# Layer-0 edge aggregation: interleaving the split-and-spread work with the duplicate-detection groups on VectorE, ScalarE and TensorE

A Trainium2 kernel in raw Bass, reviewed for correctness before it was run.

## The reference

~~~python
import numpy as np
import jax
import jax.numpy as jnp
def _softmax(x, axis=-1):
    return jax.nn.softmax(x, axis=axis)
def _gelu(x):
    return jax.nn.gelu(x, approximate=True)
def _silu(x):
    return jax.nn.silu(x)
def _sigmoid(x):
    return jax.nn.sigmoid(x)
def _layernorm(x, axis=-1, eps=1e-05):
    m = jnp.mean(x, axis=axis, keepdims=True)
    v = jnp.var(x, axis=axis, keepdims=True)
    return (x - m) / jnp.sqrt(v + eps)
def _scatter_add(tgt, idx, src, axis=0):
    return tgt.at[idx].add(src)
def _segment_sum(src, seg, n):
    return jax.ops.segment_sum(src, seg, n)
kernel_name = 'mk_gnn_preln_d4_gnn_r8_92187a'
def setup_inputs(seed: int=0):
    np.random.seed(seed)
    _w = jnp.asarray
    def _rec_inputs():
        import jax
        import jax.numpy as jnp
        _gk = jax.random.key(seed)
        x = -0.000202 + 1 * jax.random.normal(jax.random.fold_in(_gk, 1), (6250, 64), jnp.float32)
        _s = jax.random.randint(jax.random.fold_in(_gk, 2), (100000,), 0, 6250, jnp.int32)
        _d = jax.random.randint(jax.random.fold_in(_gk, 3), (100000,), 0, 6250, jnp.int32)
        _loop = jnp.arange(6250, dtype=jnp.int32)
        src = jnp.concatenate([_s, _d, _loop])
        dst = jnp.concatenate([_d, _s, _loop])
        _o = jnp.argsort(dst, stable=True)
        src = src[_o]
        dst = dst[_o]
        edge_attr_48 = 5.93493e-05 + 1.00006 * jax.random.normal(jax.random.fold_in(_gk, 12), (206250, 48), jnp.float32)
        edge_type_3 = jax.random.randint(jax.random.fold_in(_gk, 14), (206250,), 0, 3, jnp.int32)
        return (x, src, dst, edge_attr_48, edge_type_3)
    x, src, dst, edge_attr_48, edge_type_3 = _rec_inputs()
    def _L0_gnn_setup():
        import jax, jax.numpy as jnp
        import numpy as np
        N_NODES = 12500
        N_EDGES = 200000
        NODE_IN = 64
        EDGE_OUT = 48
        HIDDEN = 256
        NODE_OUT = 64
        def scatter_mean(src, index, dim_size):
            s = jax.ops.segment_sum(src, index, num_segments=dim_size)
            cnt = jax.ops.segment_sum(jnp.ones((src.shape[0],), src.dtype), index, num_segments=dim_size)
            return s / jnp.maximum(cnt, 1.0)[:, None]
        key = jax.random.key(seed)
        ks = jax.random.split(key, 8)
        x = jax.random.normal(ks[0], (N_NODES, NODE_IN), dtype=jnp.float32)
        edge_index = jax.random.randint(ks[1], (2, N_EDGES), 0, N_NODES, dtype=jnp.int64)
        edge_attr = jax.random.normal(ks[2], (N_EDGES, EDGE_OUT), dtype=jnp.float32)
        u = jax.random.normal(ks[3], (1, 16), dtype=jnp.float32)
        batch = jnp.zeros((N_NODES,), dtype=jnp.int64)
        fan1 = NODE_IN + EDGE_OUT
        W1 = jax.random.uniform(ks[4], (fan1, HIDDEN), minval=-1.0, maxval=1.0) / np.sqrt(fan1)
        b1 = jax.random.uniform(ks[5], (HIDDEN,), minval=-1.0, maxval=1.0) / np.sqrt(fan1)
        W2 = jax.random.uniform(ks[6], (HIDDEN, NODE_OUT), minval=-1.0, maxval=1.0) / np.sqrt(HIDDEN)
        b2 = jax.random.uniform(ks[7], (NODE_OUT,), minval=-1.0, maxval=1.0) / np.sqrt(HIDDEN)
        return {'x': x, 'edge_index': edge_index, 'edge_attr': edge_attr, 'u': u, 'batch': batch, 'W1': W1, 'b1': b1, 'W2': W2, 'b2': b2}
    _L0_gnn_all = _L0_gnn_setup()
    _L0_gnn_in = {k: v for k, v in _L0_gnn_all.items() if k in ('u', 'W1', 'b1', 'W2', 'b2')}
    del _L0_gnn_all
    def _L1_gnn_setup():
        import jax, jax.numpy as jnp
        import numpy as np
        N_NODES = 12500
        key = jax.random.key(seed)
        k1, k2, k3 = jax.random.split(key, 3)
        x = jax.random.normal(k1, (N_NODES, 64), dtype=jnp.float32)
        edge_index = jax.random.randint(k2, (2, 156250), 0, N_NODES, dtype=jnp.int64)
        W = jax.random.normal(k3, (128, 64), dtype=jnp.float32) * (1.0 / np.sqrt(128.0))
        b = jnp.zeros((64,), dtype=jnp.float32)
        return {'x': x, 'edge_index': edge_index, 'W': W, 'b': b}
    _L1_gnn_all = _L1_gnn_setup()
    _L1_gnn_in = {k: v for k, v in _L1_gnn_all.items() if k in ('W', 'b')}
    del _L1_gnn_all
    def _L2_gnn_setup():
        import jax, jax.numpy as jnp
        import numpy as np
        N, E, D, H = (6250, 62500, 64, 8)
        LN_EPS = 1e-05
        SM_EPS = 1e-16
        SLOPE = 0.2
        def layer_norm(x, g, b):
            mu = jnp.mean(x, axis=-1, keepdims=True)
            var = jnp.mean((x - mu) ** 2, axis=-1, keepdims=True)
            return (x - mu) * jax.lax.rsqrt(var + LN_EPS) * g + b
        key = jax.random.key(seed)
        ks = jax.random.split(key, 12)
        glorot = lambda k, shape: jax.random.normal(k, shape, jnp.float32) * np.sqrt(2.0 / (shape[0] + shape[-1]))
        return {'x': jax.random.normal(ks[0], (N, D), jnp.float32), 'edge_index': jax.random.randint(ks[1], (2, E), 0, N, jnp.int64), 'W_att': glorot(ks[2], (D, H * D)), 'att_src': glorot(ks[3], (H, D)), 'att_dst': glorot(ks[4], (H, D)), 'bias_att': jnp.zeros((D,), jnp.float32), 'W1': glorot(ks[5], (D, 2 * D)), 'b1': jnp.zeros((2 * D,), jnp.float32), 'W2': glorot(ks[6], (2 * D, D)), 'b2': jnp.zeros((D,), jnp.float32), 'ln1_g': jnp.ones((D,), jnp.float32), 'ln1_b': jnp.zeros((D,), jnp.float32), 'ln2_g': jnp.ones((D,), jnp.float32), 'ln2_b': jnp.zeros((D,), jnp.float32)}
    _L2_gnn_all = _L2_gnn_setup()
    _L2_gnn_in = {k: v for k, v in _L2_gnn_all.items() if k in ('W_att', 'att_src', 'att_dst', 'bias_att', 'W1', 'b1', 'W2', 'b2', 'ln1_g', 'ln1_b', 'ln2_g', 'ln2_b')}
    del _L2_gnn_all
    def _L3_gnn_setup():
        import jax, jax.numpy as jnp
        import numpy as np
        N_NODES = 12500
        N_EDGES = 125000
        IN_DIM = 64
        OUT_DIM = 64
        NUM_REL = 3
        key = jax.random.key(seed)
        ks = jax.random.split(key, 6)
        x = jax.random.normal(ks[0], (N_NODES, IN_DIM), dtype=jnp.float32)
        edge_index = jax.random.randint(ks[1], (2, N_EDGES), 0, N_NODES, dtype=jnp.int64)
        edge_type = jax.random.randint(ks[2], (N_EDGES,), 0, NUM_REL, dtype=jnp.int64)
        scale = 1.0 / np.sqrt(IN_DIM)
        W_rel = jax.random.uniform(ks[3], (NUM_REL, OUT_DIM, IN_DIM), dtype=jnp.float32, minval=-scale, maxval=scale)
        W_self = jax.random.uniform(ks[4], (OUT_DIM, IN_DIM), dtype=jnp.float32, minval=-scale, maxval=scale)
        b_self = jax.random.uniform(ks[5], (OUT_DIM,), dtype=jnp.float32, minval=-scale, maxval=scale)
        return {'x': x, 'edge_index': edge_index, 'edge_type': edge_type, 'W_rel': W_rel, 'W_self': W_self, 'b_self': b_self}
    _L3_gnn_all = _L3_gnn_setup()
    _L3_gnn_in = {k: v for k, v in _L3_gnn_all.items() if k in ('W_rel', 'W_self', 'b_self')}
    del _L3_gnn_all
    return {'x': x, 'src': src, 'dst': dst, 'edge_attr_48': edge_attr_48, 'edge_type_3': edge_type_3, 'L0_gnn_u': _L0_gnn_in['u'], 'L0_gnn_W1': _L0_gnn_in['W1'], 'L0_gnn_b1': _L0_gnn_in['b1'], 'L0_gnn_W2': _L0_gnn_in['W2'], 'L0_gnn_b2': _L0_gnn_in['b2'], 'L1_gnn_W': _L1_gnn_in['W'], 'L1_gnn_b': _L1_gnn_in['b'], 'L2_gnn_W_att': _L2_gnn_in['W_att'], 'L2_gnn_att_src': _L2_gnn_in['att_src'], 'L2_gnn_att_dst': _L2_gnn_in['att_dst'], 'L2_gnn_bias_att': _L2_gnn_in['bias_att'], 'L2_gnn_W1': _L2_gnn_in['W1'], 'L2_gnn_b1': _L2_gnn_in['b1'], 'L2_gnn_W2': _L2_gnn_in['W2'], 'L2_gnn_b2': _L2_gnn_in['b2'], 'L2_gnn_ln1_g': _L2_gnn_in['ln1_g'], 'L2_gnn_ln1_b': _L2_gnn_in['ln1_b'], 'L2_gnn_ln2_g': _L2_gnn_in['ln2_g'], 'L2_gnn_ln2_b': _L2_gnn_in['ln2_b'], 'L3_gnn_W_rel': _L3_gnn_in['W_rel'], 'L3_gnn_W_self': _L3_gnn_in['W_self'], 'L3_gnn_b_self': _L3_gnn_in['b_self']}
def reference(x, src, dst, edge_attr_48, edge_type_3, L0_gnn_u, L0_gnn_W1, L0_gnn_b1, L0_gnn_W2, L0_gnn_b2, L1_gnn_W, L1_gnn_b, L2_gnn_W_att, L2_gnn_att_src, L2_gnn_att_dst, L2_gnn_bias_att, L2_gnn_W1, L2_gnn_b1, L2_gnn_W2, L2_gnn_b2, L2_gnn_ln1_g, L2_gnn_ln1_b, L2_gnn_ln2_g, L2_gnn_ln2_b, L3_gnn_W_rel, L3_gnn_W_self, L3_gnn_b_self):
    import jax
    import jax.numpy as jnp
    def _L0_gnn_ref(x, edge_index, edge_attr, u, batch, W1, b1, W2, b2):
        import jax, jax.numpy as jnp
        import numpy as np
        N_NODES = 12500
        N_EDGES = 200000
        NODE_IN = 64
        EDGE_OUT = 48
        HIDDEN = 256
        NODE_OUT = 64
        def scatter_mean(src, index, dim_size):
            s = jax.ops.segment_sum(src, index, num_segments=dim_size)
            cnt = jax.ops.segment_sum(jnp.ones((src.shape[0],), src.dtype), index, num_segments=dim_size)
            return s / jnp.maximum(cnt, 1.0)[:, None]
        edge_attr_agg = scatter_mean(edge_attr, edge_index[0], x.shape[0])
        combined = jnp.concatenate([x, edge_attr_agg], axis=1)
        h = jax.nn.relu(combined @ W1 + b1)
        return h @ W2 + b2
    def _L1_gnn_ref(x, edge_index, W, b):
        import jax, jax.numpy as jnp
        import numpy as np
        N_NODES = 12500
        n = x.shape[0]
        row, col = (edge_index[0], edge_index[1])
        neigh = jax.ops.segment_sum(x[row], col, num_segments=n)
        count = jax.ops.segment_sum(jnp.ones_like(col, dtype=x.dtype), col, num_segments=n)
        count = jnp.where(count == 0, jnp.asarray(1.0, x.dtype), count)
        neigh = neigh / count[:, None]
        x_aggr = jnp.concatenate([x, neigh], axis=-1)
        out = x_aggr @ W + b
        return jax.nn.relu(out)
    def _L2_gnn_ref(x, edge_index, W_att, att_src, att_dst, bias_att, W1, b1, W2, b2, ln1_g, ln1_b, ln2_g, ln2_b):
        import jax, jax.numpy as jnp
        import numpy as np
        N, E, D, H = (6250, 62500, 64, 8)
        LN_EPS = 1e-05
        SM_EPS = 1e-16
        SLOPE = 0.2
        def layer_norm(x, g, b):
            mu = jnp.mean(x, axis=-1, keepdims=True)
            var = jnp.mean((x - mu) ** 2, axis=-1, keepdims=True)
            return (x - mu) * jax.lax.rsqrt(var + LN_EPS) * g + b
        n = x.shape[0]
        h = (x @ W_att).reshape(n, H, D)
        a_src = jnp.einsum('nhc,hc->nh', h, att_src)
        a_dst = jnp.einsum('nhc,hc->nh', h, att_dst)
        loops = jnp.arange(n, dtype=edge_index.dtype)
        src = jnp.concatenate([edge_index[0], loops])
        dst = jnp.concatenate([edge_index[1], loops])
        e = a_src[src] + a_dst[dst]
        e = jnp.where(e > 0, e, SLOPE * e)
        m = jax.ops.segment_max(e, dst, num_segments=n)
        e = jnp.exp(e - m[dst])
        s = jax.ops.segment_sum(e, dst, num_segments=n)
        alpha = e / (s[dst] + SM_EPS)
        msg = alpha[:, :, None] * h[src]
        out = jax.ops.segment_sum(msg, dst, num_segments=n)
        att_out = out.mean(axis=1) + bias_att
        x1 = layer_norm(att_out + x, ln1_g, ln1_b)
        ff = jax.nn.relu(x1 @ W1 + b1) @ W2 + b2
        return layer_norm(ff + x1, ln2_g, ln2_b)
    def _L3_gnn_ref(x, edge_index, edge_type, W_rel, W_self, b_self):
        import jax, jax.numpy as jnp
        import numpy as np
        N_NODES = 12500
        N_EDGES = 125000
        IN_DIM = 64
        OUT_DIM = 64
        NUM_REL = 3
        out = x @ W_self.T + b_self
        src = x[edge_index[0]]
        msg = jnp.zeros((src.shape[0], W_rel.shape[1]), dtype=x.dtype)
        for r in range(W_rel.shape[0]):
            msg = msg + jnp.where((edge_type == r)[:, None], src @ W_rel[r].T, 0.0)
        out = out.at[edge_index[1]].add(msg)
        return jax.nn.relu(out)
    edge_index = jnp.stack([src, dst])
    batch0 = jnp.zeros((6250,), jnp.int32)
    h = jnp.maximum(_layernorm(x, axis=-1), 0.0)
    x = x + _L0_gnn_ref(h, edge_index, edge_attr_48, L0_gnn_u, batch0, L0_gnn_W1, L0_gnn_b1, L0_gnn_W2, L0_gnn_b2)
    h = jnp.maximum(_layernorm(x, axis=-1), 0.0)
    x = x + _L1_gnn_ref(h, edge_index, L1_gnn_W, L1_gnn_b)
    h = jnp.maximum(_layernorm(x, axis=-1), 0.0)
    x = x + _L2_gnn_ref(h, edge_index, L2_gnn_W_att, L2_gnn_att_src, L2_gnn_att_dst, L2_gnn_bias_att, L2_gnn_W1, L2_gnn_b1, L2_gnn_W2, L2_gnn_b2, L2_gnn_ln1_g, L2_gnn_ln1_b, L2_gnn_ln2_g, L2_gnn_ln2_b)
    h = jnp.maximum(_layernorm(x, axis=-1), 0.0)
    x = x + _L3_gnn_ref(h, edge_index, edge_type_3, L3_gnn_W_rel, L3_gnn_W_self, L3_gnn_b_self)
    return x
_drawn_inputs = setup_inputs
def setup_inputs(seed=0):
    import zlib
    import numpy as np
    out = dict(_drawn_inputs(seed))
    spreads = {'L1_gnn_b': (0.0, 0.1),
     'L2_gnn_bias_att': (0.0, 0.1),
     'L2_gnn_b1': (0.0, 0.331),
     'L2_gnn_b2': (0.0, 0.1),
     'L2_gnn_ln1_g': (1.0, 0.2),
     'L2_gnn_ln1_b': (0.0, 0.1),
     'L2_gnn_ln2_g': (1.0, 0.2),
     'L2_gnn_ln2_b': (0.0, 0.1)}
    factors = {'edge_attr_48': 3.158,
     'L2_gnn_att_src': 8.0,
     'L2_gnn_att_dst': 8.0,
     'L3_gnn_b_self': 3.989}
    for name, (base, spread) in spreads.items():
        noise = np.random.default_rng([zlib.crc32(name.encode()), seed]).standard_normal(out[name].shape)
        drawn = base * np.exp(spread * noise) if base else spread * noise
        out[name] = jnp.asarray(drawn.astype(out[name].dtype))
    for name, factor in factors.items():
        out[name] = (out[name] * factor).astype(out[name].dtype)
    return out
~~~

## The kernel before

This version passed the check below.

Parts that the change does not touch are left out, as marked.

~~~python
import concourse.bass as bass
from concourse import mybir
from contextlib import ExitStack
f32, i32, bf16 = mybir.dt.float32, mybir.dt.int32, mybir.dt.bfloat16
ALU = mybir.AluOpType
ACT = mybir.ActivationFunctionType
X = mybir.AxisListType.X
P = 128
D = 64
FE = 48
HEADS = 8
HD = HEADS * D
HALF = 26
NACC = 4
JB = 7
BD = 16
GROUP = 4
QUAD = 8
RING = 6
SPLITS = 3
WORDS = SPLITS * HEADS // 2
ROW = D + 1 + WORDS
KEPT = D + 2
BIG = 1e30
BN = 4
HOTS = 4
HS = 20
NZ = HALF - HS
ZB = 10
LN_EPS = 1e-5
# ... lines 31 to 33 left out
class Chain:
    KINDS = ("c", "hw", "sw") + tuple(f"side{n}{t}" for n in range(4) for t in ("", "hw"))
    UNIT = {k: 1 if k == "c" or k[-1].isdigit() else 16 for k in KINDS}
# ... lines 37 to 39 left out
    def prepare(self):
        used = {s[2] for s in self.steps} | ({"c", "pace"} if self.loops else set())
        self.sem = {k: self.ctx.enter_context(self.nc.semaphore(f"{self.name}_{k}")) for k in sorted(used)}
# ... lines 43 to 102 left out
def build(nc, x, src, dst, edge_attr, edge_type, w0a, b0a, w0b, b0b, w1, b1, watt, att_s, att_d, batt, wf1, bf1, wf2,
          bf2, g1, be1, g2, be2, w3, b3, out):
    N, E = x.shape[0], src.shape[0]
    T = -(-E // (P * 2 * HALF)) * 2 * HALF
    EP = P * T
    J = -(-(N + 1) // (P * JB)) * JB
    NP = P * J
    HI = NP // P
    TF = E // P
    REST = E - TF * P
    DUMP = NP
    TAILE = E - (P - 1) * T
    PN, TAILN = N // J, N - N // J * J
    NB = NP // BD
    NQ = -(-(EP // P + NB) // (QUAD * RING)) * RING
    KP = NQ * QUAD
    KW = -(-KP // P)
    BP = NB // 4
    NH = BD * HEADS
    KW4 = -(-(EP // P + NP // BN) // P)
    KP4 = KW4 * P
    HB = HI * BN
    HP = P // 2
    assert TF == T - 1 and 0 < REST < P and 0 < TAILE <= T and HI <= P and PN == P - 1 and 0 < TAILN < J
    def dram(name, shape, dt=f32):
        return nc.dram_tensor(name, shape, dt).ap()
# ... lines 129 to 149 left out
    with top:
        def sb(name, shape, dt=f32, ctx=top):
            return ctx.enter_context(nc.sbuf_tensor(name, shape, dt))
        def sem(name, into=None):
            if into is None:
                return top.enter_context(nc.semaphore(name))
            into.append(nc.alloc_semaphore(name))
# ... lines 157 to 160 left out
        banks = top.enter_context(nc.psum_tensor("banks", [P, 8, 512], f32))
# ... lines 162 to 182 left out
        def normalise(ch, dst_t, src_t, tmp, relu=True, gain=None, shift=None):
            full = [P, J, D]
            s3, q3 = st[:, :].unsqueeze(2), st2[:, :].unsqueeze(2)
            V = "vector"
# ... lines 187 to 316 left out
        V = "vector"
# ... lines 318 to 335 left out
        GROUPS = [(r, min(r + 4, HS)) for r in range(0, HS, 4)]
        NG = len(GROUPS)
        assert NG % 2 and 2 * HS % NACC == 0 and NZ % 2 == 0
        W0 = FE + 1
        ZA = -(-J // ZB)
        ZW = [min(ZB, J - a * ZB) * W0 for a in range(ZA)]
        HAT = ps[ZA - 1][:, 448:448 + HI]
# ... lines 343 to 499 left out
        with ExitStack() as ctx:
# ... lines 501 to 509 left out
            ohhi = [sb(f"onehot_hi{h}", [P, HALF, HI], bf16, ctx) for h in range(2)]
            dig = [sb(f"src_digits{h}", [P, NZ, ZA + 1], f32, ctx) for h in range(2)]
            LOOPS = T // (2 * HALF)
            room = [part[:, :, :].rearrange("p j f -> p (j f)"), both[:, :, :].rearrange("p j f -> p (j f)")]
# ... lines 514 to 520 left out
            place0 = [borrow(0, ZA * P, bf16).rearrange("p (a c) -> p a c", c=P) for k in range(2)]
            left0 = [borrow(0, NZ * W0).rearrange("p (r f) -> p r f", f=W0) for n in range(2)]
            high0 = [borrow(0, NZ * W0, bf16).rearrange("p (r f) -> p r f", f=W0) for n in range(2)]
            HH = 2 * LOOPS
            digs = borrow(1, (HH + 1) * NZ * (ZA + 1))
            dig_v = digs[:, 0:HH * NZ * (ZA + 1)].rearrange("p (h r c) -> p h r c", r=NZ, c=ZA + 1)
            dig_i = borrow(1, HH * NZ, i32).rearrange("p (h r) -> p h r", r=NZ)
            dig_p, dig_j, dig_a = (borrow(1, HH * NZ).rearrange("p (h r) -> p h r", r=NZ) for n in range(3))
            src_z = src0f[:, 0:T].rearrange("p (h r) -> p h r", r=HALF)[:, :, HS:HALF]
            s_attr = [sem(f"l0_attr{h}") for h in range(2)]
            s_stage, s_psrc, s_eq, s_sum, s_val, s_hot, s_hist, s_dup, s_tgt, s_vfree, s_acc = (
                sem(f"l0_{n}") for n in ("staged", "src_rows", "equal", "summed", "values", "onehots", "hist",
                                         "dup", "targets", "val_free", "pace"))
            s_high, s_left, s_spread, s_z, s_dig, s_digits = (
                sem(f"l0_{n}") for n in ("high_parts", "rests", "spread", "z_added", "digits_staged", "digits"))
            s_add = [sem(f"l0_acc{k}") for k in range(NACC)]
            s_init, s_tail, s_pack = sem("l0_init"), sem("l0_tail"), sem("l0_packed")
            attr_v = edge_attr[0:P * TF, :].rearrange("(p t) f -> p t f", t=TF)
            with nc.Block() as block:
# ... lines 540 to 542 left out
                        e.wait_ge(s_pack, i * 2 + h + 1)
                        t0 = (i * 2 + h) * HALF
                        if last:
                            e.dma_start(attr[h][:, HALF - 1, :], zero[:, 0:FE]).then_inc(s_tail, 16)
                            e.wait_ge(s_tail, 16)
                            e.dma_start(attr[h][0:REST, HALF - 1, :], edge_attr[P * TF:E, :]).then_inc(s_tail, 16)
                            e.wait_ge(s_tail, 32)
                            e.dma_start(attr[h][:, 0:HALF - 1, :], attr_v[:, t0:TF, :]).then_inc(s_attr[h], 16)
                        else:
                            e.dma_start(attr[h][:, :, :], attr_v[:, bass.ds(t0, HALF), :]).then_inc(s_attr[h], 16)
                    if LOOPS > 1:
                        with e.Fori(0, LOOPS - 1) as i:
                            load(i, 0)
                            load(i, 1)
                    load(LOOPS - 1, 0)
                    load(LOOPS - 1, 1, last=True)
                    tail0.run("sync", e)
                @block.tensor
                def _(e):
                    e.sem_inc(s_sum, 2 * NG + 1)
                    e.sem_inc(s_z, 2)
                    e.sem_inc(s_hist, 1)
                    e.wait_ge(s_init, 1)
                    for a in range(ZA):
                        e.matmul(ps[a][:, :], ident[:, :], zero[:, 0:512], start=True, stop=False)
                    def counts(h):
                        for r in range(HALF):
                            last = e.matmul(HAT, ohlo[h][:, r, :], ohhi[h][:, r, :], start=False, stop=False)
                        last.then_inc(s_hist, 1)
                    with e.Fori(0, LOOPS) as i:
                        for h in range(2):
                            hh = i * 2 + h
                            e.wait_ge(s_stage, hh + 1)
                            def rows(k):
                                lo, hi = GROUPS[k]
                                e.wait_ge(s_eq, hh * NG + k + 2)
                                for r in range(lo, hi):
                                    last = e.transpose(ps[5][:, (r - lo) * P:(r - lo + 1) * P],
                                                       bc(sfs[h][:, r:r + 1], [P, P]), ident[:, :])
                                last.then_inc(s_psrc, 1)
                            def sums(k):
                                lo, hi = GROUPS[k]
                                e.wait_ge(s_eq, hh * NG + k + 3)
                                e.wait_ge(s_val, hh * NG + k + 2)
                                if k == 0:
                                    e.wait_ge(s_pack, hh + 3)
                                for r in range(lo, hi):
                                    o = ps[6][:, (r - lo) * D:(r - lo + 1) * D]
                                    same_src = eq[(h + k) % 2][:, r - lo, :]
                                    last = e.matmul(o[:, 0:FE + 1], same_src, pack[h][:, r, :], start=True, stop=True)
                                last.then_inc(s_sum, 1)
                            def z_add(m):
                                e.wait_ge(s_spread, hh * NZ + m + 2)
                                for a in range(ZA):
                                    for n in range(SPLITS):
                                        last = e.matmul(ps[a][:, 0:ZW[a]], place0[m % 2][:, a, :],
                                                        spread0[m % 2][n].rearrange("p b f -> p (b f)")[:, 0:ZW[a]],
                                                        start=False, stop=False)
                                last.then_inc(s_z, 1)
                            rows(0)
                            for k in range(1, NG):
                                rows(k)
                                sums(k - 1)
                            e.wait_ge(s_hot, hh + 1)
                            counts(1 - h)
                            sums(NG - 1)
                            for m in range(NZ):
                                z_add(m)
                    e.wait_ge(s_hot, HH + 1)
                    counts(1)
                    for a in range(ZA):
                        last = e.matmul(ps[a][:, :], ident[:, :], zero[:, 0:512], start=False, stop=True)
                    last.then_inc(s_hist, 1)
                    tail0.run("tensor", e)
                @block.vector
                def _(e):
                    e.tensor_copy(ps[7][:, 0:P], iota[:, :])
                    e.memset(digs[:, HH * NZ * (ZA + 1):(HH + 1) * NZ * (ZA + 1)], 0.0)
                    e.memset(ohlo[1][:, :, :], 0.0)
                    e.memset(ohhi[1][:, :, :], 0.0)
                    for h in range(2):
                        e.memset(val[h][:, :, FE + 1:D], 0.0)
                        last = e.memset(pack[h][:, :, FE:FE + 1], 1.0)
                    last.then_inc(s_init, 1)
                    e.sem_inc(s_eq, 2)
                    e.sem_inc(s_hot, 1)
                    e.sem_inc(s_left, 2)
                    e.sem_inc(s_spread, 1)
                    e.wait_ge(s_init, 1)
                    e.tensor_scalar(dig_i, src_z, 21400.0, None, ALU.mult).then_inc(s_digits, 1)
                    e.wait_ge(s_digits, 1)
                    e.tensor_scalar(dig_i, dig_i, 20, None, ALU.logical_shift_right).then_inc(s_digits, 1)
                    e.wait_ge(s_digits, 2)
                    e.tensor_copy(dig_p, dig_i).then_inc(s_digits, 1)
                    e.wait_ge(s_digits, 3)
                    e.scalar_tensor_tensor(dig_j, dig_p, -float(J), src_z, ALU.mult, ALU.add).then_inc(s_digits, 1)
                    e.wait_ge(s_digits, 4)
                    e.tensor_scalar(dig_i, dig_j, 6554.0, None, ALU.mult).then_inc(s_digits, 1)
                    e.wait_ge(s_digits, 5)
                    e.tensor_scalar(dig_i, dig_i, 16, None, ALU.logical_shift_right).then_inc(s_digits, 1)
                    e.wait_ge(s_digits, 6)
                    e.tensor_copy(dig_a, dig_i).then_inc(s_digits, 1)
                    e.tensor_scalar(dig_p, dig_p, 1.0, None, ALU.add).then_inc(s_digits, 1)
                    e.wait_ge(s_digits, 8)
                    for a in range(ZA):
                        e.scalar_tensor_tensor(dig_v[:, :, :, a], dig_a, float(a), dig_p, ALU.is_equal, ALU.mult)
                    e.scalar_tensor_tensor(dig_v[:, :, :, ZA], dig_a, -float(ZB), dig_j, ALU.mult, ALU.add)\
                     .then_inc(s_digits, 1)
                    e.wait_ge(s_digits, 9)
                    e.tensor_scalar(dig_v[:, :, :, 0:ZA].rearrange("p h r c -> p (h r) c"),
                                    dig_v[:, :, :, 0:ZA].rearrange("p h r c -> p (h r) c"), -1.0, None, ALU.add)\
                     .then_inc(s_digits, 1)
                    def rest_one(hh, h):
                        e.wait_ge(s_high, 2 * hh + 1)
                        e.tensor_tensor(left0[0], pack[h][:, HS:HALF, :], high0[0], ALU.subtract).then_inc(s_left, 1)
                    def rest_two(hh, h):
                        e.wait_ge(s_high, 2 * hh + 2)
                        e.wait_ge(s_left, 2 * hh + 3)
                        e.tensor_tensor(left0[1], left0[0], high0[1], ALU.subtract).then_inc(s_left, 1)
                    def spread(hh, h, m):
                        if m == 0:
                            e.wait_ge(s_dig, hh + 1)
                            e.wait_ge(s_left, 2 * hh + 4)
                        e.wait_ge(s_z, hh * NZ + m + 1)
                        e.tensor_tensor(place0[m % 2], bc(ps[7][:, 0:P].unsqueeze(1), [P, ZA, P]),
                                        bc(dig[h][:, m, 0:ZA].unsqueeze(2), [P, ZA, P]), ALU.is_equal)
                        for n, t in enumerate((pack[h][:, HS + m, :], left0[0][:, m, :], left0[1][:, m, :])):
                            last = e.scalar_tensor_tensor(spread0[m % 2][n], bc(ps[7][:, 0:ZB].unsqueeze(2), [P, ZB, W0]),
                                                          dig[h][:, m, ZA:ZA + 1], bc(t.unsqueeze(1), [P, ZB, W0]),
                                                          ALU.is_equal, ALU.mult)
                        last.then_inc(s_spread, 1)
                    with e.Fori(0, LOOPS) as i:
                        for h in range(2):
                            hh = i * 2 + h
                            t0 = hh * HALF
                            e.wait_ge(s_stage, hh + 1)
                            for k, (lo, hi) in enumerate(GROUPS):
                                G, n, m = hh * NG + k, hi - lo, (h + k) % 2
                                e.wait_ge(s_psrc, G + 1)
                                e.wait_ge(s_sum, G + 2 * NG)
                                e.wait_ge(s_eq, G + 1)
                                for r in range(lo, hi):
                                    e.scalar_tensor_tensor(scr[4 * m + r - lo][:, :], ps[5][:, (r - lo) * P:(r - lo + 1) * P],
                                                           sfs[h][:, r:r + 1], lower[:, :], ALU.is_equal, ALU.mult,
                                                           accum_out=dups[h][:, r:r + 1])
                                e.tensor_tensor(eq[m][:, 0:n, :], ps[5][:, 0:n * P].rearrange("p (r j) -> p r j", j=P),
                                                bc(sfs[h][:, lo:hi].unsqueeze(2), [P, n, P]), ALU.is_equal)\
                                 .then_inc(s_eq, 1)
                                if k == 1:
                                    rest_one(hh, h)
                                if k == 2:
                                    rest_two(hh, h)
                            e.wait_ge(s_eq, (hh + 1) * NG + 2)
                            e.tensor_scalar(dups[h][:, :], dups[h][:, :], 0.0, None, ALU.is_equal).then_inc(s_dup, 1)
                            e.wait_ge(s_dup, hh * 3 + 1)
                            e.scalar_tensor_tensor(tgt[:, :], sfs[h][:, :], dumprow[:, 0:1], dups[h][:, :],
                                                   ALU.subtract, ALU.mult).then_inc(s_dup, 1)
                            e.wait_ge(s_dup, hh * 3 + 2)
                            e.tensor_scalar(tgt[:, :], tgt[:, :], dumprow[:, 0:1], None, ALU.add).then_inc(s_dup, 1)
                            e.wait_ge(s_dup, hh * 3 + 3)
                            e.wait_ge(s_vfree, hh + 1)
                            e.tensor_copy(idx[h][:, 0:HS], tgt[:, :]).then_inc(s_tgt, 1)
                            for m in range(NZ):
                                spread(hh, h, m)
                            e.wait_ge(s_hist, hh + 1)
                            e.tensor_tensor(ohlo[h][:, :, :], bc(ps[7][:, 0:P].unsqueeze(1), [P, HALF, P]),
                                            bc(dlo[:, bass.ds(t0, HALF)].unsqueeze(2), [P, HALF, P]), ALU.is_equal)
                            e.tensor_tensor(ohhi[h][:, :, :], bc(ps[7][:, 0:HI].unsqueeze(1), [P, HALF, HI]),
                                            bc(dhi[:, bass.ds(t0, HALF)].unsqueeze(2), [P, HALF, HI]),
                                            ALU.is_equal).then_inc(s_hot, 1)
                    e.wait_ge(s_hist, 2 * LOOPS + 3)
                    e.wait_ge(s_z, HH * NZ + 2)
                    e.wait_ge(s_dig, HH + 1)
                    tail0.run("vector", e)
                @block.scalar
                def _(e):
                    e.wait_ge(s_init, 1)
                    e.sem_inc(s_val, 2)
                    e.sem_inc(s_pack, 2)
                    e.copy(sfs[0][:, :], src0f[:, 0:HS]).then_inc(s_stage, 1)
                    def digits_of(hh, h):
                        e.wait_ge(s_spread, hh * NZ + 1)
                        e.copy(dig[1 - h][:, :, :], digs[:, bass.ds((hh + 1) * NZ * (ZA + 1), NZ * (ZA + 1))]
                               .rearrange("p (r c) -> p r c", c=ZA + 1)).then_inc(s_dig, 1)
                    e.wait_ge(s_digits, 10)
                    e.copy(dig[0][:, :, :], digs[:, 0:NZ * (ZA + 1)].rearrange("p (r c) -> p r c", c=ZA + 1)).then_inc(s_dig, 1)
                    with e.Fori(0, LOOPS) as i:
                        for h in range(2):
                            hh = i * 2 + h
                            e.wait_ge(s_tgt, hh + 2)
                            e.copy(sfs[1 - h][:, :], src0f[:, bass.ds((hh + 1) * HALF, HS)]).then_inc(s_stage, 1)
                            e.wait_ge(s_attr[h], (i + 1) * 16)
                            e.copy(pack[h][:, :, 0:FE], attr[h][:, :, :]).then_inc(s_pack, 1)
                            e.wait_ge(s_pack, hh + 3)
                            e.wait_ge(s_left, 2 * hh + 1)
                            e.copy(high0[0], pack[h][:, HS:HALF, :]).then_inc(s_high, 1)
                            e.wait_ge(s_vfree, hh + 1)
                            for k, (lo, hi) in enumerate(GROUPS):
                                n = hi - lo
                                e.wait_ge(s_sum, hh * NG + k + 1 + 2 * NG + 1)
                                e.copy(val[h][:, lo:hi, 0:FE + 1],
                                       ps[6][:, 0:n * D].rearrange("p (u f) -> p u f", f=D)[:, :, 0:FE + 1])\
                                 .then_inc(s_val, 1)
                                if k == 0:
                                    e.wait_ge(s_left, 2 * hh + 3)
                                    e.copy(high0[1], left0[0]).then_inc(s_high, 1)
                                if k == 1:
                                    digits_of(hh, h)
                    tail0.run("scalar", e)
                @block.gpsimd
                def _(e):
                    e.sem_inc(s_vfree, 1)
                    e.sem_inc(s_tgt, 2)
                    for k in range(NACC):
                        e.dma_start(acc_d[k][0:1, :], zero[0:1, 0:D]).then_inc(s_add[k], 16)
                    with e.Fori(0, LOOPS) as i:
                        for h in range(2):
                            hh = i * 2 + h
                            e.wait_ge(s_tgt, hh + 3)
                            e.wait_ge(s_val, (hh + 1) * NG + 2)
                            for r in range(HS):
                                q, k = divmod(h * HS + r, NACC)
                                e.wait_ge(s_add[k], (i * (2 * HS // NACC) + q) * 16 + 16)
                                e.sem_inc(s_acc, 1)
                                e.indirect_dma_start(acc_d[k], bass.IndirectOffsetOnAxis(ap=idx[h][:, r:r + 1], axis=0),
                                                     val[h][:, r, :], None, compute_op=ALU.add).then_inc(s_add[k], 16)
                                if r == NACC - 1:
                                    e.sem_inc(s_vfree, 1)
                    for k in range(NACC):
                        e.wait_ge(s_add[k], 16 * (LOOPS * (2 * HS // NACC) + 1))
        src_w4, dst_w4 = srcs[:, 0:KP4].bitcast(i32), digits[:, 0:KP4].bitcast(i32)
        retired4 = []
        s_win4 = [sem(f"quad_windows{w}", retired4) for w in range(KW4 // 5)]
        with ExitStack() as ctx:
            agg = sb("agg", [P, J, D], f32, ctx)
            w0a_s = sb("w0a", [D + FE, 256], f32, ctx)
            w0b_s = sb("w0b", [P, 2, D], f32, ctx)
            b0a_s = sb("b0a", [P, 2], f32, ctx)
            b0b_s = sb("b0b", [P, D], f32, ctx)
            V = "vector"
            ch = chain("nodes0")
            more = [part] + [sb(f"accumulator{k}", [P, J, D], f32, ctx) for k in range(2, NACC)]
            ch.add("sync", lambda e, i: [
                e.dma_start(t[:, :, :], per_node(acc_d[k][0:NP, :])) for k, t in enumerate([agg] + more)] + [
                e.dma_start(w0a_s[:, :], w0a),
                e.dma_start(w0b_s[:, :, :], w0b.rearrange("(c p) n -> p c n", p=P)),
                e.dma_start(b0a_s[:, :], b0a), e.dma_start(b0b_s[:, :], b0b.partition_broadcast(P))], "hw", NACC + 4)
            def windows(e, i):
                for w in range(KW4):
                    for t, d in ((src_w4, srcp_d), (dst_w4, dstp_d)):
                        e.indirect_dma_start(t[:, w * P:(w + 1) * P], None, d.rearrange("(a b) -> a b", b=P),
                                             bass.IndirectOffsetOnAxis(ap=first4_i[:, w:w + 1], axis=1))\
                         .then_inc(s_win4[w // 5], 16)
            ch.beside("gpsimd", windows)
            for t in more:
                ch.add(V, lambda e, i, t=t: e.tensor_tensor(agg[:, :, :], agg[:, :, :], t[:, :, :], ALU.add))
            ch.add(V, lambda e, i: e.tensor_tensor(agg[:, :, 0:FE], agg[:, :, 0:FE], both[:, :, D:D + FE], ALU.add))
            ch.add(V, lambda e, i: e.tensor_tensor(cntz[:, :], cntz[:, :], agg[:, :, FE], ALU.add))
            ch.add(V, lambda e, i: e.tensor_scalar(st[:, :], cntz[:, :], 1.0, None, ALU.max))
            ch.add(V, lambda e, i: e.reciprocal(st[:, :], st[:, :]))
            ch.add(V, lambda e, i: e.tensor_tensor(both[:, :, D:D + FE], agg[:, :, 0:FE],
                                                   bc(st[:, :].unsqueeze(2), [P, J, FE]), ALU.mult))
            ch.add(V, lambda e, i: e.tensor_tensor(xs[:, :, :], xs[:, :, :], bc(b0b_s[:, :].unsqueeze(1), [P, J, D]),
                                                   ALU.add))
            def mlp0(lp, k, lo, n, pb):
                step = sb(f"both_step{k}", [P, n, D + FE], f32, ctx)
                ct = sb(f"both_t{k}", [D + FE, n * P], f32, ctx)
                ht = sb(f"hidden_t{k}", [P, 2, n * P], f32, ctx)
                lp.add(V, lambda e, i: e.tensor_copy(step[:, :, :], both[:, bass.ds(i * JB + lo, n), :]))
                lp.add("tensor", transposes(step, D + FE, n, pb[0]))
                lp.add("scalar", lambda e, i: e.copy(ct[:, :], pb[0][0:D + FE, 0:n * P]))
                def up(e, i):
                    for c in range(2):
# ... lines 816 to 840 left out
        def edge_pass(name, table, index, gbuf):
            LP = T // (2 * HALF)
# ... lines 843 to 845 left out
            with nc.Block() as block:
                @block.scalar
                def _(e):
                    with e.Fori(0, LP) as i:
                        for h in range(2):
                            hh = i * 2 + h
                            e.wait_ge(s_run, hh + 1)
                            e.copy(idx[h][:, :], index[:, bass.ds(hh * HALF, HALF)])
                            e.copy(mask[h][:, :], same[:, bass.ds(hh * HALF, HALF)]).then_inc(s_idx, 1)
                @block.gpsimd
                def _(e):
# ... lines 857 to 919 left out
        with ExitStack() as ctx:
            NT = 2 * KW4
            NQD = HP // 4
            MM = 2 * HI
            CHUNK = [m * MM // (NQD - 1) for m in range(NQD)]
# ... lines 925 to 958 left out
            with nc.Block() as block:
# ... lines 960 to 1058 left out
                def _(e):
                    e.sem_inc(s_evac, 2)
                    e.sem_inc(s_postc, 1)
                    def codes(i, s, w):
                        e.wait_ge(s_wt, w + 2)
                        e.copy(code[s][:, :, :], ps[7][:, 0:2 * P].rearrange("p (c k) -> p c k", c=2)
                               [:, :, s * HP:(s + 1) * HP]).then_inc(s_code, 1)
                    def turn(e, i, s):
                        if real(i, s, 0):
                            for q in range(NQD):
# ... lines 1069 to 1072 left out
                                if q == 0 and real(i, s, 2):
                                    e.wait_ge(s_prod, 2 * i + s - 1)
                                e.copy(table[s][:, 4 * q:4 * q + 4, :].rearrange("p (a b) c -> p a (b c)", a=2),
                                       banks[:, q % 2 * 2:q % 2 * 2 + 2, 0:2 * HB]).then_inc(s_evac, 1)
                                if q == 2 and s == 0:
# ... lines 1078 to 1084 left out
                    def post(i, s):
                        e.wait_ge(s_post, 2 * i + s + 1)
                        e.wait_ge(s_st4[s], 16 * i)
                        e.copy(outs[s][0:HP, :], ps[6][0:HP, 0:BN * D]).then_inc(s_postc, 1)
                    codes(0, 0, 0)
                    for s in range(2):
# ... lines 1091 to 1167 left out
        with ExitStack() as ctx:
# ... lines 1169 to 1180 left out
            def dense1(lp, k, lo, n, pb):
# ... lines 1182 to 1189 left out
                lp.add("tensor", transposes(pair, 2 * D, n, pb[0]))
                lp.add("scalar", lambda e, i: e.copy(pt[:, :], pb[0][:, 0:n * P]))
                def product(e, i):
                    for j in range(n):
# ... lines 1194 to 1224 left out
        with ExitStack() as ctx:
# ... lines 1226 to 1254 left out
            ROWS = [s * HEADS for s in range(SPLITS)] + [SPLITS * HEADS, SPLITS * HEADS + 4]
# ... lines 1256 to 1259 left out
            TG = [(j, min(j + 4, J)) for j in range(0, J, 4)]
            LB = 512 // (2 * HEADS)
# ... lines 1262 to 1277 left out
            with nc.Block() as block:
# ... lines 1279 to 1366 left out
                def _(e):
                    e.copy(pk[:, :, 0:D], hs[:, :, :]).then_inc(s_pk, 1)
                    for k, (lo, hi) in enumerate(TG):
                        e.wait_ge(s_tr, k + 1)
                        if k > 1:
                            e.wait_ge(s_log2, k - 1)
                        e.copy(ht[k % 2][:, 0:(hi - lo) * P], ps[2 + k % 2][0:D, 0:(hi - lo) * P]).then_inc(s_ht, 1)
                    e.wait_ge(s_fresh, 2)
                    for w in range(KW):
                        e.wait_ge(s_lt, w + 1)
                        e.copy(att_dst[:, w * P:(w + 1) * P], ps[2 + w % 2][:, 0:P]).then_inc(s_lout, 1)
                        e.copy(self_logit[:, w * P:(w + 1) * P], ps[2 + w % 2][:, P:2 * P]).then_inc(s_lout, 1)
                @block.vector
                def _(e):
# ... lines 1381 to 1481 left out
        ROUNDS = NQ // RING
        HALFQ = QUAD // GROUP
        W1 = D + 1
        with ExitStack() as ctx:
# ... lines 1486 to 1505 left out
            SMALL = 9
# ... lines 1507 to 1523 left out
            with nc.Block() as block:
# ... lines 1525 to 1537 left out
                def _(e):
# ... lines 1539 to 1543 left out
                    def slot(i, u):
                        j = i * RING + u
                        if not isinstance(i, int) or i:
                            e.wait_ge(s_got[u], i * 16 * QUAD)
                        e.copy(slots[u][:, :], slot_src[:, bass.ds(j * QUAD, QUAD)]).then_inc(s_slot, 1)
                    def logit_tags(i, u):
                        j = i * RING + u
                        e.wait_ge(s_got[u], i * 16 * QUAD + 16 * QUAD)
                        e.wait_ge(s_tag, j + 1)
                        e.copy(tags[u % 2][:, :, 0:SPLITS * HEADS], rows[u][:, :, D + 1:ROW].bitcast(bf16)).then_inc(s_as, 1)
                    def tags_out(i, u):
                        j = i * RING + u
                        e.wait_ge(s_tag, j + 3)
                        e.wait_ge(s_y, j + 1)
                        e.copy(tagt[u % 2][:, :, :],
                               ps[0].bitcast(bf16)[:, 0:HALFQ * P].rearrange("p (h a) -> p h a", a=P)).then_inc(s_tagc, 1)
                    def exps(i, u):
# ... lines 1561 to 1567 left out
                    def prob_out(i, u):
                        j = i * RING + u
                        e.wait_ge(s_turn, j + 3)
                        e.wait_ge(s_sum, j + RING - 1)
                        e.copy(prob[u % 2][:, :, :], t8).then_inc(s_prob, 1)
                    def parts(i, u):
                        j = i * RING + u
                        e.wait_ge(s_sum, j + RING + 1)
                        e.wait_ge(s_run, j + 1)
                        e.copy(part[u % 2][:, :, 1:1 + QUAD].rearrange("p f (b r) -> p f b r", r=GROUP),
                               banks[:, 5:7, 0:GROUP * W1].rearrange("p b (r f) -> p f b r", f=W1)).then_inc(s_part, 1)
                    def run_out(i, u):
                        j = i * RING + u
                        e.wait_ge(s_run, j + 3)
                        e.wait_ge(s_kept[u], i * 16 + 16)
                        e.copy(kept[u][:, :, 0:W1], acc[u % 2][:, :, 1:1 + QUAD].rearrange("p f r -> p r f")).then_inc(s_out, 1)
                    def turn(i, u):
                        if real(i, u):
# ... lines 1586 to 1604 left out
                def _(e):
# ... lines 1606 to 1609 left out
                    def turn_tags(i, u):
# ... lines 1611 to 1618 left out
                        last.then_inc(s_tag, 1)
                    def spread(i, u):
                        j = i * RING + u
                        e.wait_ge(s_tagc, j + 2)
# ... lines 1623 to 1644 left out
                    def turn(i, u):
                        if real(i, u):
                            spread(i, u)
                        if real(*at(i, u, 1)):
                            turn_tags(*at(i, u, 1))
# ... lines 1650 to 1761 left out
        with ExitStack() as ctx:
            UD = 4
            UH = UD * HEADS
            UNITS = [(g, q) for g in range(4) for q in range(BD // UD)]
            NU = len(UNITS)
            GR = 4
# ... lines 1768 to 1786 left out
            with nc.Block() as block:
# ... lines 1788 to 1867 left out
                def _(e):
# ... lines 1869 to 1872 left out
                    for v, (g, q) in enumerate(UNITS):
                        if v + 1 < NU:
                            exp(v + 1)
                        for d in range(UD):
                            e.wait_ge(s_t, UD * v + d + 1)
                            if v > 1:
                                e.wait_ge(s_proj, v - 1)
                            e.copy(turned[v % 2][:, d, :], ps[d][:, 0:HEADS // 2 * BP]).then_inc(s_tc, 1)
                        e.wait_ge(s_proj, v + 1)
                        n0 = g * BD + q * UD
                        e.copy(attn[0:BP, n0:n0 + UD, :], ps[4 + v % 2][0:BP, 0:UD * D].rearrange("p (d f) -> p d f", f=D))\
                         .then_inc(s_out, 1)
                @block.tensor
# ... lines 1886 to 1906 left out
        with ExitStack() as ctx:
# ... lines 1908 to 1930 left out
            def ffn(lp, k, lo, n, pb):
# ... lines 1932 to 1936 left out
                lp.add("tensor", transposes(step, D, n, pb[0]))
                lp.add("scalar", lambda e, i: e.copy(xt[:, :], pb[0][0:D, 0:n * P]))
                lp.add("tensor", lambda e, i: e.matmul(pb[1][:, 0:n * P], wf1_s[:, :], xt[:, :], start=True, stop=True))
                lp.add("scalar", lambda e, i: e.activation(hid[:, :], pb[1][:, 0:n * P], ACT.Relu, bias=bf1_s[:, 0:1]))
# ... lines 1941 to 1957 left out
        with ExitStack() as ctx:
# ... lines 1959 to 1964 left out
            def relations(lp, k, lo, n, pb):
# ... lines 1966 to 1969 left out
                lp.add("tensor", transposes(step, D, n, pb[0]))
                lp.add("scalar", lambda e, i: e.copy(ht[:, :], pb[0][0:D, 0:n * P]))
                def relate(e, i):
                    for j in range(n):
# ... lines 1974 to 1977 left out
                def evacuate(e, i):
                    e.wait_ge(s_rel[k], i * 48 + 48)
                    for j in range(n):
                        o = pb[1 + j // 2][:, (j % 2) * 256:(j % 2) * 256 + 192].rearrange("p (r f) -> p r f", f=D)
                        last = e.copy(rel[:, :, j, :], o)
                    return last
                lp.add("scalar", evacuate)
# ... lines 1985 to 2013 left out
def kernel(**inputs):
# ... lines 2015 to 2032 left out
    for name, a in given.items():
        a = _np.ascontiguousarray(a)
        arrays[f"in_{name}"] = a
        args.append(nc.dram_tensor(f"in_{name}", a.shape, mybir.dt.from_np(a.dtype), kind="ExternalInput").ap())
    args.append(nc.dram_tensor("out", g["x"].shape, f32, kind="ExternalOutput").ap())
# ... lines 2038 to 2041 left out
~~~

## The change

In each half-step, 20 of the 26 edge columns go through duplicate detection and scatter-add DMA, while the other 6 (`NZ`) are split into three bf16 parts, spread, and added into PSUM by matmul. The change moves the splitting (`rest_one`, `rest_two`, `high0`) to the head of the half-step and issues spreads 0 to 3 between the five groups. TensorE gets z_adds 0 to 2 between its `rows` and `sums`, and the remainder runs after the groups as before. The aim is to fill the gaps in which VectorE and TensorE wait on each other, with unchanged arithmetic.

~~~diff
--- before.py
+++ after.py
@@ -602,12 +602,14 @@
                             rows(0)
                             for k in range(1, NG):
                                 rows(k)
                                 sums(k - 1)
+                                if k > 1:
+                                    z_add(k - 2)
                             e.wait_ge(s_hot, hh + 1)
                             counts(1 - h)
                             sums(NG - 1)
-                            for m in range(NZ):
+                            for m in range(NG - 2, NZ):
                                 z_add(m)
                     e.wait_ge(s_hot, HH + 1)
                     counts(1)
                     for a in range(ZA):
@@ -675,8 +677,9 @@
                         for h in range(2):
                             hh = i * 2 + h
                             t0 = hh * HALF
                             e.wait_ge(s_stage, hh + 1)
+                            rest_one(hh, h)
                             for k, (lo, hi) in enumerate(GROUPS):
                                 G, n, m = hh * NG + k, hi - lo, (h + k) % 2
                                 e.wait_ge(s_psrc, G + 1)
                                 e.wait_ge(s_sum, G + 2 * NG)
@@ -687,12 +690,12 @@
                                                            accum_out=dups[h][:, r:r + 1])
                                 e.tensor_tensor(eq[m][:, 0:n, :], ps[5][:, 0:n * P].rearrange("p (r j) -> p r j", j=P),
                                                 bc(sfs[h][:, lo:hi].unsqueeze(2), [P, n, P]), ALU.is_equal)\
                                  .then_inc(s_eq, 1)
-                                if k == 1:
-                                    rest_one(hh, h)
-                                if k == 2:
+                                if k == 0:
                                     rest_two(hh, h)
+                                if k < NG - 1:
+                                    spread(hh, h, k)
                             e.wait_ge(s_eq, (hh + 1) * NG + 2)
                             e.tensor_scalar(dups[h][:, :], dups[h][:, :], 0.0, None, ALU.is_equal).then_inc(s_dup, 1)
                             e.wait_ge(s_dup, hh * 3 + 1)
                             e.scalar_tensor_tensor(tgt[:, :], sfs[h][:, :], dumprow[:, 0:1], dups[h][:, :],
@@ -701,9 +704,9 @@
                             e.tensor_scalar(tgt[:, :], tgt[:, :], dumprow[:, 0:1], None, ALU.add).then_inc(s_dup, 1)
                             e.wait_ge(s_dup, hh * 3 + 3)
                             e.wait_ge(s_vfree, hh + 1)
                             e.tensor_copy(idx[h][:, 0:HS], tgt[:, :]).then_inc(s_tgt, 1)
-                            for m in range(NZ):
+                            for m in range(NG - 1, NZ):
                                 spread(hh, h, m)
                             e.wait_ge(s_hist, hh + 1)
                             e.tensor_tensor(ohlo[h][:, :, :], bc(ps[7][:, 0:P].unsqueeze(1), [P, HALF, P]),
                                             bc(dlo[:, bass.ds(t0, HALF)].unsqueeze(2), [P, HALF, P]), ALU.is_equal)
@@ -735,18 +738,17 @@
                             e.copy(pack[h][:, :, 0:FE], attr[h][:, :, :]).then_inc(s_pack, 1)
                             e.wait_ge(s_pack, hh + 3)
                             e.wait_ge(s_left, 2 * hh + 1)
                             e.copy(high0[0], pack[h][:, HS:HALF, :]).then_inc(s_high, 1)
+                            e.wait_ge(s_left, 2 * hh + 3)
+                            e.copy(high0[1], left0[0]).then_inc(s_high, 1)
                             e.wait_ge(s_vfree, hh + 1)
                             for k, (lo, hi) in enumerate(GROUPS):
                                 n = hi - lo
                                 e.wait_ge(s_sum, hh * NG + k + 1 + 2 * NG + 1)
                                 e.copy(val[h][:, lo:hi, 0:FE + 1],
                                        ps[6][:, 0:n * D].rearrange("p (u f) -> p u f", f=D)[:, :, 0:FE + 1])\
                                  .then_inc(s_val, 1)
-                                if k == 0:
-                                    e.wait_ge(s_left, 2 * hh + 3)
-                                    e.copy(high0[1], left0[0]).then_inc(s_high, 1)
                                 if k == 1:
                                     digits_of(hh, h)
                     tail0.run("scalar", e)
                 @block.gpsimd
~~~

## The check

The check is the build for the chip, then a run in the instruction-level simulator with its race detector on. The run must end, and the outputs must be finite and agree with the reference within bounds. The ways it can end:

A. it passes
B. a data race: two accesses to the same memory (SBUF, PSUM or DRAM) that nothing orders, a PSUM bank conflict among them
C. a semaphore race: a wait that different increments can meet, or an increment or clear that is not ordered with a wait and can change what the wait sees
D. deadlock or hang: instructions wait on each other for ever, whether the build finds the cycle, the simulator stops, or the run times out
E. NaN or inf turns up in an output or on the way
F. wrong values: finite, but they differ from the reference by more than the check allows
G. a read of memory that was never written or still holds another tile's data, or an access out of bounds
H. the build refuses the kernel: no space, an operand or instruction that the hardware rules do not allow, or a check of the builder such as low-precision accumulation
I. the chip stops the program with an error

## The review, before the run

Sizes: `HS` = 20 gives `NG` = 5 groups. `NZ` = 6, J = 49, `ZA` = 5, T = 1612, `LOOPS` = 31, `HH` = 62.

**Coverage.** TensorE runs `z_add(k - 2)` for k = 2..4, which is 0, 1, 2, then `range(NG - 2, NZ)`, which is 3, 4, 5. VectorE spreads 0..3 inside the groups, then `range(NG - 1, NZ)`, which is 4, 5. Each index occurs once and in ascending order on both engines. `s_spread` and `s_z` therefore keep their numbering, and the final `wait_ge(s_z, HH * NZ + 2)` is still exact.

**Double buffers `place0`, `spread0`.** With Z = hh·6 + m, a spread waits `s_z` ≥ Z + 1. After the initial 2, that means z_add Z−2 is done. `z_add` waits `s_spread` ≥ Z + 2, which means spread Z is done. Six is even, so parity holds across half-steps. Safe.

**Deadlock, one half-step.**
- `rest_one` needs `s_high` ≥ 2hh+1. ScalarE gives this after finishing hh−1 and copying `pack`. That needs `sums(4)` of hh−1, whose inputs VectorE has already produced.
- `high0[1]` needs `s_left` ≥ 2hh+3, which `rest_one` gives. `rest_two` follows group 0.
- `spread(0)` needs `s_dig` ≥ hh+1, set in ScalarE's previous half-step. Spreads 0 and 1 need z_adds 4 and 5 of hh−1.
- `spread(2)` needs `z_add(0)`, behind `rows(2)` and `sums(1)`. `sums(1)` needs the first `val` copy, which needs `s_vfree` ≥ hh+1 from GPSIMD's previous half-step. Nothing there waits on `spread(2)`.
- `spread(3)` needs `z_add(1)`, behind `rows(3)` and `sums(2)`. `spread(4)` needs `z_add(2)`, behind `sums(3)` and ahead of the `s_hot` wait.
- `spread(5)` needs `z_add(3)`, behind `counts` and `sums(4)`. `s_hot` ≥ hh+1 is the previous half-step's one-hots. No cycle.

**Semaphores.** `s_left` starts at 2 and rises by 2 per half-step, from VectorE only. `s_high` rises by 2, from ScalarE only. No wait can be met by a rival increment.

**Buffers.**
- `high0[0]` is rewritten after `s_left` ≥ 2hh+1, when `rest_one(hh-1)` has read it. `high0[1]` is rewritten after 2hh+3, past `rest_two(hh-1)`. Safe.
- ScalarE reads `left0[0]` before its second `s_high` increment, and the next `rest_one` waits beyond that. Safe.
- `left0[1]`: `rest_two` runs after group 0's `s_psrc` wait. TensorE issued `rows(0)` after z_add 5 of hh−1, so all earlier spreads are finished. Safe.
- `dig[1-h]` is overwritten only after `s_spread` ≥ hh·NZ+1. `pack[h]` is overwritten after `s_tgt` ≥ hh+2, past the hh−2 spreads. Safe.

**PSUM.** Banks 0 to 4 are written only by TensorE in this loop. The `start=True` matmuls are in bank 6 and the transposes in bank 5, so they cannot clear the written-bits of banks 0 to 4. Bank 5's and bank 6's handshakes are unchanged, and VectorE alone uses bank 7. Accumulation order per column is the same, so numerics are unchanged.

**Least trusted place.** `rest_one(hh)` now stands before the group loop and overwrites `left0[0]`. Spreads 4 and 5 of hh−1 read that buffer.

Formerly `rest_one` came after `wait_ge(s_psrc, G + 1)`, which through z_add 5 proved those reads complete. Now it waits only on `s_stage` and `s_high`. Both trace back at most to `s_tgt` of hh−1 and `sums(4)`, which precede spread 4 and z_add 3. No semaphore covers the last two reads.

What remains is VectorE's program order: reads first, then two large one-hot instructions, then the write. The Trainium skill's "VectorE: DVE Perf Modes" page reports same-engine read-after-write as unsafe, and "PSUM — Partial Sum Buffer" calls the VectorE queue strict FIFO. Likely, though neither page states it: A write following earlier reads in that FIFO cannot disturb their data, so values stay right.

The open risk is a detector that demands completion for this pair too. The eight `scr` scratch tiles hint that it is strict about same-engine write-after-write. A wait on `s_spread` ≥ hh·NZ+1 before `rest_one` would close it.

Chances: A 57%, B 32%, C 2%, D 4%, E 1%, F 2%, G 1%, H 1%, I 0%.

Forecast: A.

## The result

The version failed with a data race.

~~~text
RaceCondition: Single-core race (core 0)
WRITE(part) without proper synchronization with prior op READ(part) which is DVE instruction #97, but this WRITE is only synchronized with DVE instructions through #94.
Prior Instruction I-945 : DVE TensorScalarPtr out=[dt.bfloat16@part_set+490:[[6272, 128], [1, 490]]] in=[dt.float32@banks_set+3584:[[4096, 128], [1, 10], [0, 49]], dt.float32@src_digits0_set+29:[[36, 128], [1, 1]], dt.float32@part_set+2306:[[3136, 128], [0, 10], [1, 49]]] op0=AluOpType.is_equal reverse0=False op1=AluOpType.mult reverse1=False apply_transpose=False is_tensor_scalar_addr=False is_scalar_tensor_tensor=True is_tensor_tensor_scan=False negate_second_output=False 
Current Instruction I-977 : DVE TensorTensor wait:S[l0_high_parts]>=R[DVE_tmp_974] out=[dt.float32@part_set+2110:[[3136, 128], [1, 294]]] in=[dt.float32@attr_and_one1_set+980:[[1274, 128], [1, 294]], dt.bfloat16@part_set+5396:[[6272, 128], [1, 294]]] op=AluOpType.subtract  update:S[l0_rests]++1
~~~

## The repair

A later version passed the same check. Against the failing version:

~~~diff
--- before.py
+++ after.py
@@ -650,18 +650,19 @@
                         e.scalar_tensor_tensor(dig_v[:, :, :, a], dig_a, float(a), dig_p, ALU.is_equal, ALU.mult)
                     e.scalar_tensor_tensor(dig_v[:, :, :, ZA], dig_a, -float(ZB), dig_j, ALU.mult, ALU.add)\
                      .then_inc(s_digits, 1)
                     e.wait_ge(s_digits, 9)
                     e.tensor_scalar(dig_v[:, :, :, 0:ZA].rearrange("p h r c -> p (h r) c"),
                                     dig_v[:, :, :, 0:ZA].rearrange("p h r c -> p (h r) c"), -1.0, None, ALU.add)\
                      .then_inc(s_digits, 1)
                     def rest_one(hh, h):
                         e.wait_ge(s_high, 2 * hh + 1)
+                        e.wait_ge(s_spread, hh * NZ + 1)
                         e.tensor_tensor(left0[0], pack[h][:, HS:HALF, :], high0[0], ALU.subtract).then_inc(s_left, 1)
                     def rest_two(hh, h):
                         e.wait_ge(s_high, 2 * hh + 2)
                         e.wait_ge(s_left, 2 * hh + 3)
                         e.tensor_tensor(left0[1], left0[0], high0[1], ALU.subtract).then_inc(s_left, 1)
                     def spread(hh, h, m):
                         if m == 0:
                             e.wait_ge(s_dig, hh + 1)
                             e.wait_ge(s_left, 2 * hh + 4)
~~~

## Why

The fault is where `rest_one(hh, h)` now stands: at the head of VectorE's half-step, right after `e.wait_ge(s_stage, hh + 1)`. It overwrites `left0[0]`. The last two spreads of the previous half-step read that buffer, and no wait in front of the write proves those reads complete.

The operands in the message identify both instructions.

- **The write.** It reads `attr_and_one1` at offset 980 = 20 · 49, which is `pack[1][:, HS:HALF, :]`. It carries a wait on `l0_high_parts` and increments `l0_rests`. That is `rest_one` with h = 1, writing `left0[0]` at float32 offset 2110.
- **The read.** It takes 49 values at 2306 = 2110 + 4 · 49 and a scalar from `src_digits0` at 29 = 4 · 6 + 5. That is `left0[0][:, 4, :]` with `dig[0][:, 4, ZA:ZA + 1]`. It is the n = 1 product of `spread(hh, 0, 4)`, in the half-step just before. The value of `i` is not shown.

The gap from #94 to #97 fits the code. Spread 4 issues its `place0` comparison, then n = 0, then n = 1, so n = 1 comes three instructions after the `tensor_copy` into `idx[h]` that increments `s_tgt`.

The wait on `s_high` reaches exactly that copy:

- In half-step hh, ScalarE waits `e.wait_ge(s_tgt, hh + 2)` before it copies `high0[0]`.
- `s_tgt` starts at 2, so hh + 2 needs hh increments from VectorE, the last from half-step hh−1.
- That increment comes before spreads 4 and 5.

ScalarE's other waits on this path, such as `s_left` and `s_sum`, reach no later VectorE instruction. The read at m = 5 is uncovered in the same way, though the message names only m = 4.

The earlier version had the ordering indirectly. `rest_one` followed group 1, behind `e.wait_ge(s_psrc, G + 1)`. TensorE issued `rows(0)` of hh after `z_add(5)` of hh−1. That z_add waits `s_spread` ≥ (hh−1)·6 + 5 + 2 = 6hh + 1, which means all six spreads of hh−1 are finished. Moving the call ahead of the groups dropped this chain.

The repair is one line in `rest_one`: `e.wait_ge(s_spread, hh * NZ + 1)`. `s_spread` starts at 1 and gains 6 per half-step, so 6hh + 1 means every spread through half-step hh−1 has completed. The increment is on the n = 2 product, which follows the n = 1 read on the same engine. At hh = 0 the initial 1 meets the wait. Later the increments it needs come from instructions that VectorE issued earlier, so the wait adds no cycle.

This cures the missing order rather than hiding it, because the write now waits for completion of the reads. Nothing else differs between the two versions. The interleaved `z_add` calls, the split spreads and the earlier `high0[1]` copy all stand in the version that passed.

The evidence does not settle whether values would have gone wrong without the wait, since the detector stopped the run.

## On a chip

Harm is unlikely, but nothing shown measures it: both accesses are on VectorE, and between the last read of `left0[0]` and the write the code issues the n = 2 product and two large one-hot instructions. The Trainium skill's "VectorE: DVE Perf Modes" reports stale data for a same-engine read after write, removed by a semaphore or one intervening instruction, and gives no case of one instruction's write disturbing an earlier instruction's read. No run on a chip was made.

## The review in hindsight

The review named the cause and even the repair, yet forecast A. It wrote "No semaphore covers the last two reads" and proposed "A wait on `s_spread` ≥ hh·NZ+1 before `rest_one`", which is the line later added.

The step that fell short is the weight given to what the review itself called "The open risk". "A write following earlier reads in that FIFO cannot disturb their data, so values stay right." was not refuted, but neither page states it, and it answers whether the numbers survive. The check also runs a race detector, and the review judged it more likely than not, without support, that in-order issue on one engine would satisfy it.

The printed code leaned the other way. `rest_two` waits `e.wait_ge(s_left, 2 * hh + 3)` on VectorE's own increment, and the `s_digits` chain does the same at every dependent step, so there program order on this engine was not being relied on for dependent accesses. Those are reads after writes, so they are a strong hint about write after read, not proof. The review had also shown that the passing version held this very ordering and that the change dropped it. That should have moved B above A.

## What to carry to other kernels

When an instruction moves earlier, list each buffer it overwrites and find the wait that proves the last readers complete, including readers on the same engine. An ordering may have come indirectly through another engine's semaphore, as `s_psrc` carried `s_spread` here, and moving the instruction ahead of that wait loses it without any visible edit to a semaphore. This race detector did not accept in-order issue on VectorE as ordering a write after a read, so a gap found there should be forecast as a race even when the values look safe.
